# A change to a kernel

A Trainium2 kernel in raw Bass. Each change is traced through the code before it is run; then its result is given, and at the end why.

## The inputs

From the reference program:

~~~python
kernel_name = 'mk_audio_tower_d2_tok_audfeat1024_r4_10583d'
~~~

The reference program's inputs, by name, type and shape:

~~~text
x: float32 [64, 64, 256]
L0_tok_W1: float32 [1024, 256]
L0_tok_b1: float32 [256]
L0_tok_W2: float32 [256, 256]
L0_tok_b2: float32 [256]
L0_attn_w_q: float32 [256, 256]
L0_attn_w_k: float32 [256, 256]
L0_attn_w_v: float32 [256, 256]
L0_attn_w_o: float32 [256, 256]
L0_ffn_w_gate: float32 [256, 8]
L0_ffn_w_expert: float32 [256, 256]
L0_ffn_b_expert: float32 [256]
L1_attn_phazor_real: float32 [256]
L1_attn_phazor_imag: float32 [256]
L1_attn_phazor_init_real: float32 [256]
L1_attn_phazor_init_imag: float32 [256]
L1_attn_last_conv_real: float32 [256]
L1_attn_last_conv_imag: float32 [256]
L1_ffn_Wg: float32 [256, 8]
L1_ffn_W1: float32 [8, 256, 512]
L1_ffn_W2: float32 [8, 256, 512]
L1_ffn_W3: float32 [8, 512, 256]
~~~

## The kernel

This version passes the check below. Parts that the changes do not touch are left out, as marked.

~~~python
from contextlib import ExitStack
import concourse.bass as bass
from concourse import mybir
F32 = mybir.dt.float32
BF16 = mybir.dt.bfloat16
I32 = mybir.dt.int32
ALU = mybir.AluOpType
ACT = mybir.ActivationFunctionType
AX = mybir.AxisListType.X
def audio_tower_kernel(
    nc, x, W1, b1, W2, b2, w_q, w_k, w_v, w_o, w_gate, w_expert, b_expert,
    ph_re, ph_im, pi_re, pi_im, lc_re, lc_im, Wg, M1, M2, M3, out,
):
    P = 128
    B, V, T_IN = x.shape
    DM = W1.shape[1]
    CH = DM // P
    STRIDE = 8
    L = T_IN // STRIDE
    NTOK = B * L
    TILES = NTOK // P
    TS = 4
    STEPS = TILES // TS
# ... lines 24 to 26 left out
    NH = 16
# ... lines 28 to 30 left out
    E = w_gate.shape[1]
    DE = DM + E
# ... lines 33 to 37 left out
    EARLY = 2 * TS
    FIRST = TILES - TS
    FULL_EARLY, FULL = ((2 * n * P - E * (P - 1) + P - 1) // P for n in (EARLY, FIRST))
    MORE = FULL - FULL_EARLY
    HP = P // 2
    WHOLE = 2 * NTOK // P - FULL - E // 2
    REST = E + WHOLE
    SLOTS = FULL + REST
    ORDER = "TTWTTWTTWTWT"
    MIXED = FULL + len(ORDER)
    HALVED = [FULL + n for n, kind in enumerate(ORDER) if kind == "T"]
    UNCUT = [FULL + n for n, kind in enumerate(ORDER) if kind == "W"]
    COLUMN = list(range(SLOTS))
    for n, j in enumerate(HALVED + UNCUT):
        COLUMN[j] = FULL + n
    assert len(HALVED) == E
# ... lines 54 to 63 stand in the diff
        def sem(name):
            return ctx.enter_context(nc.semaphore(name))
        def part(t, lo, n):
            a = t[:]
            if len(a.shape) > 2:
                a = a.rearrange(" ".join(["p"] + [f"d{i}" for i in range(len(a.shape) - 1)]) + " -> p ("
                                + " ".join(f"d{i}" for i in range(len(a.shape) - 1)) + ")")
            return a[:, lo:lo + n]
        ident_b = sb("ident_b", [P, P], BF16)
        ident = sb("ident", [P, P])
        ones = sb("ones", [P, P])
        ones_b = sb("ones_b", [P, P], BF16)
        tri_b = sb("tri_b", [P, P], BF16)
        batch_mean = sb("batch_mean", [P, P])
        mhalf = sb("mhalf", [P, TS])
        rank_w = sb("rank_w", [P, E])
        slot_no = sb("slot_no", [P, SLOTS])
        ones_e = sb("ones_e", [P, E])
        row_no = sb("row_no", [P, P])
# ... lines 83 to 89 stand in the diff
        WE = sb("WE", [P, CH, DE])
        bias3 = sb("bias3", [P, 2, DM], BF16)
        Wgs = sb("Wgs", [P, CH, E])
# ... lines 93 to 98 left out
        H = sb("H", [P, TILES, DM])
        EO = sb("EO", [P, TS, DE])
# ... lines 101 to 112 left out
        Eb = sb("Eb", [P, 2, NH, 32])
# ... lines 114 to 136 left out
        in_row = [part(m, 0, 2 * TS * P).rearrange("p (k t m) -> p k t m", k=2, t=TS) for m in (xqT, xq, oq, oqT)]
        def slot_tiles(m, lo, n, t):
            return part(m, lo, n * t).bitcast(BF16).rearrange("p (k t a) -> p k t a", k=2, t=t)
        def table_tiles_of(m, lo, n, t):
            return part(m, lo, 2 * n * t).bitcast(BF16).rearrange("p (k t w a) -> p k t w a", k=2, t=t, w=2)
        def gate_tiles(m, lo, n, t):
            return part(m, lo, 3 * n * t).bitcast(BF16).rearrange("p (k t m a) -> p k t m a", k=2, t=t, m=3)
        def cmp_rows(lo, n):
            return part(W2s, lo, n * E).rearrange("p (a e) -> p a e", e=E)
        n0, n1 = FULL_EARLY * EARLY, MORE * FIRST
        in_slot = [slot_tiles(W2s, 0, FULL_EARLY, EARLY), slot_tiles(W2s, 0, MORE, FIRST),
                   slot_tiles(EO, 0, REST, TILES)]
        tables = [table_tiles_of(W2s, n0, FULL_EARLY, EARLY), table_tiles_of(W2s, n1, MORE, FIRST),
                  table_tiles_of(EO, REST * TILES, REST, TILES)]
        gate_table = [gate_tiles(W2s, 3 * n0, FULL_EARLY, EARLY), gate_tiles(PT, 0, MORE, FIRST),
                      gate_tiles(vtok, 0, REST, TILES)]
        cmp = [cmp_rows(6 * n0, FULL_EARLY), cmp_rows(6 * n0, MORE), cmp_rows(3 * n1, E), cmp_rows(3 * n1 + E * E, WHOLE)]
        assert 6 * n0 + E * FULL_EARLY <= CH * DM and 3 * n1 <= 6 * n0
        xrow = part(KT, 0, 2 * DM).rearrange("p (u d) -> p u d", u=2)
        xrT = part(KT, 2 * DM, 2 * DM).rearrange("p (u c n) -> p u c n", u=2, c=CH)
        actT = part(KT, 4 * DM, 2 * HID).rearrange("p (u c n) -> p u c n", u=2, c=HC)
        x4T = [m.rearrange("p (c n) -> p c n", c=CH) for m in
               [part(vtok, 0, CH * SN)] * (STEPS - 1) + [part(WT, 0, 2 * CH * SN).bitcast(F32)]]
# ... lines 160 to 166 stand in the diff
                rsb=[P, TS], am=[P, TS], sa=[P, TS], s=[P, TS], sw=[P, 4, TS]).items()}
        SB1, SD, SE = stats("in"), stats("att"), stats("ssm")
        SR = SB1
# ... lines 170 to 179 left out
        r0 = part(tmpT, 0, 8 * TS * E).rearrange("p (s t e) -> p s t e", s=8, t=TS)
# ... lines 181 to 183 left out
        mask2 = sb("mask2", [P, TILES + 1, E], BF16)
# ... lines 185 to 190 left out
        dst_high = sb("dst_high", [HP, E], I32)
# ... lines 192 to 199 left out
        psum = ctx.enter_context(nc.psum_tensor("psum", [P, 8, 512], F32))
        bank = [psum[:, i, :] for i in range(8)]
        def banks(i):
            return psum[:, i:i + 2, :].rearrange("p a b -> p (a b)")
        d_w1, d_x0, d_x1, d_w2, d_b, d_att = (
            sem(n) for n in "d_w1 d_x0 d_x1 d_w2 d_b d_att".split())
# ... lines 206 to 214 stand in the diff
            sem(n) for n in "g_const g_pow g_input_im g_turned v_state_re v_state_im".split())
        g_decay = sem("g_decay")
        v_tile, v_dst, v_ssm_added = (sem(n) for n in "v_tile v_dst v_ssm_added".split())
        v_chain, v_ask, v_batch_in, v_xq_rows, v_batch_att, v_oq_rows = (
            sem(n) for n in "v_chain v_ask v_batch_in v_xq_rows v_batch_att v_oq_rows".split())
        v_att_added, v_norm2, v_scales, v_qk, v_less_max, v_probsT = (
            sem(n) for n in "v_att_added v_norm2 v_scales v_qk v_less_max v_probsT".split())
        v_att_rows, v_abs_sum, v_ternary, v_ssm_out, v_mask = (
            sem(n) for n in "v_att_rows v_abs_sum v_ternary v_ssm_out v_mask".split())
        v_mask2, v_slot_expert, v_exp, v_gated, v_gate_in = (
            sem(n) for n in "v_mask2 v_slot_expert v_exp v_gated v_gate_in".split())
        v_logit_gap, v_norm3_in, v_norm4_in, v_columns_read, v_hot, v_row, v_src = (
            sem(n) for n in "v_logit_gap v_norm3_in v_norm4_in v_columns_read v_hot v_row v_src".split())
        v_kept, v_ffn_added, v_ranked, v_scan_in = (sem(n) for n in "v_kept v_ffn_added v_ranked v_scan_in".split())
        v_norm1_in, v_att_scale, a_norm1, a_att_quant, a_in_quant, a_norm2 = (
            sem(n) for n in "v_norm1_in v_att_scale a_norm1 a_att_quant a_in_quant a_norm2".split())
        p_abs_sum, p_ternaryT, p_layer1, p_layer2, p_batch_in, p_xqT = (
            sem(n) for n in "p_abs_sum p_ternaryT p_layer1 p_layer2 p_batch_in p_xqT".split())
        p_qkv, p_scores, p_values, p_batch_att, p_oqT, p_proj = (
            sem(n) for n in "p_qkv p_scores p_values p_batch_att p_oqT p_proj".split())
        p_norm2T, p_expert, p_places, p_places2, p_norm3T, p_ssm_rows = (
            sem(n) for n in "p_norm2T p_expert p_places p_places2 p_norm3T p_ssm_rows".split())
        p_norm4T, p_logits, p_slotT, p_up_h, p_up_g, p_actT = (
            sem(n) for n in "p_norm4T p_logits p_slotT p_up_h p_up_g p_actT".split())
        p_down, p_table = (
            sem(n) for n in "p_down p_table".split())
        a_norm3, a_norm4, a_ternaryT, a_pad, a_hidden, a_xqT = (
            sem(n) for n in "a_norm3 a_norm4 a_ternaryT a_pad a_hidden a_xqT".split())
        a_qkv, a_exp, a_oqT, a_norm2T, a_norm3T, a_norm4T = (
            sem(n) for n in "a_qkv a_exp a_oqT a_norm2T a_norm3T a_norm4T".split())
        a_pair_gate, a_gate, a_decay, a_slotT, a_silu, a_actT = (
            sem(n) for n in "a_pair_gate a_gate a_decay a_slotT a_silu a_actT".split())
        a_slot_out, a_embed, a_expert, a_k_masked, a_part = (
            sem(n) for n in "a_slot_out a_embed a_expert a_k_masked a_part".split())
        a_sorted, v_biases, a_plane, v_plane = (
            sem(n) for n in "a_sorted v_biases a_plane v_plane".split())
# ... lines 251 to 259 left out
        def delivered(j):
            return 16 * (j + 1 + sum(h <= j for h in HALVED))
# ... lines 262 to 264 left out
        LAGS = range(6)
# ... lines 266 to 268 left out
        def _(sp):
            w1_v = W1.rearrange("(v s r) d -> s v r d", s=2, r=STRIDE)
            xv = x.rearrange("b v t -> v b t")
            def load_x(i):
                s_x = (d_x0, d_x1)[i % 2]
                sp.dma_start(xin[0:64, i % 2], xv[:, SB * i:SB * (i + 1), :]).then_inc(s_x, 16)
                sp.dma_start(xin[64:128, i % 2, :, 0:T_IN - STRIDE],
                             xv[:, SB * i:SB * (i + 1), STRIDE:T_IN]).then_inc(s_x, 16)
            load_x(0)
            for s in range(2):
                sp.dma_start(W1s[64 * s:64 * s + 64], w1_v[s]).then_inc(d_w1, 16)
            for n, w in enumerate((w_q, w_k, w_v, w_o)):
                sp.dma_start(wraw[:, n, :].rearrange("p (c i) -> p c i", c=CH),
                             w.rearrange("(c p) i -> p c i", p=P)).then_inc(d_att, 16)
            sp.dma_start(W2s[:], W2.rearrange("(c p) d -> p c d", p=P)).then_inc(d_w2, 16)
            load_x(1)
            sp.dma_start(WE[:, :, 0:DM], w_expert.rearrange("(c p) d -> p c d", p=P)).then_inc(d_we, 16)
            sp.dma_start(WE[:, :, DM:], w_gate.rearrange("(c p) d -> p c d", p=P)).then_inc(d_we, 16)
            sp.dma_start(Wgs[:], Wg.rearrange("(c p) d -> p c d", p=P)).then_inc(d_we, 16)
            for i in range(2, STEPS):
                sp.wait_ge(a_plane, RH)
# ... lines 290 to 297 stand in the diff
                    sp.wait_ge(p_values, BT * i)
                for b in range(BT):
                    for t in range(TS):
                        sp.dma_start(Vx[32 * t:32 * t + 32, b, t].rearrange("k h n -> k (h n)"),
                                     vtok[32 * b:32 * b + 32, t].rearrange("k h n -> k (h n)")).then_inc(d_vp, 16)
                if i == 1:
                    sp.wait_ge(a_sorted, STEPS - 1)
                    sp.wait_ge(v_plane, (STRIDE - RH) * STEPS)
                    sp.dma_start(M3s[:], M3.rearrange("e (c p) d -> p e c d", p=P)).then_inc(d_m3, 16)
                if i == 2:
                    sp.wait_ge(p_layer1, CH * STEPS)
                    sp.dma_start(M2s[:], M2.rearrange("e (c p) h -> p e c h", p=P)).then_inc(d_moe, 16)
            sp.wait_ge(p_values, BT * STEPS)
            sp.wait_ge(p_layer2, TS * STEPS)
            sp.dma_start(M1s[:], M1.rearrange("e (c p) h -> p e c h", p=P)).then_inc(d_moe, 16)
            for i in range(STEPS):
# ... lines 314 to 324 stand in the diff
            gp = nc.gpsimd
# ... lines 326 to 338 stand in the diff
            gp.affine_select(out=tri_b[:], in_=tri_b[:], compare_op=ALU.is_ge, fill=0.0, base=0,
                             pattern=[[1, P]], channel_multiplier=-1).then_inc(g_const, 1)
# ... lines 341 to 347 stand in the diff
            gp.memset(Vx, 0.0).then_inc(g_const, 1)
            gp.iota(row_p[:], pattern=[[0, 1]], base=0, channel_multiplier=1,
# ... lines 350 to 356 stand in the diff
            asked = [0]
            def power(dst, src):
                asked[0] += 1
                pool.wait_ge(v_ask, asked[0])
                gp.tensor_tensor(dst, src, mhalf[:, 0:src.shape[-1]], ALU.pow).then_inc(g_pow, 1)
# ... lines 362 to 364 left out
            def table(a):
                return a.rearrange("p c (a l) -> p c a l", a=1).to_broadcast([P, CH, SB, L])
            def input_im(i):
                pool.wait_ge(v_scan_in, i + 1)
                wait(pool, v_ssm_out, i)
                gp.tensor_tensor(cbl(uI), cbl(xT3), table(Wi[:]), ALU.mult).then_inc(g_input_im, 1)
            def turn_re(i):
                uRs = uR[i % 2]
                pool.wait_ge(v_state_re, i + 1)
                gp.tensor_tensor(cbl(uRs), cbl(uRs), table(CT[:, :, 0:L]), ALU.mult).then_inc(g_turned, 1)
            def turn_im(i):
                pool.wait_ge(v_state_im, i + 1)
                gp.tensor_tensor(cbl(uI), cbl(uI), table(ST[:, :, 0:L]), ALU.mult).then_inc(g_turned, 1)
            for slot in range(SLOTS_OF_STEPS):
                iA, iB, iC, iD, iN, iS = (step_of(slot, lag) for lag in LAGS)
                if iA == 0:
                    pool.wait_ge(a_decay, 1)
                    gp.memset(RT, 0.0).then_inc(g_decay, 1)
# ... lines 383 to 420 left out
            def fetch(j):
                if j == 0:
                    pool.wait_ge(d_xs[0], 16)
                    pool.wait_ge(d_xs[1], 16)
                    pool.wait_ge(v_src, 1)
                if j == FULL_EARLY:
                    pool.wait_ge(d_xs[2], 16)
                    pool.wait_ge(v_src, 2)
                if j == FULL:
                    pool.wait_ge(d_xs[last], 16)
                    pool.wait_ge(v_src, 3)
                wait(pool, p_slotT, j - 1)
                rows = xs[0:(EARLY if j < FULL_EARLY else FIRST) * P, :] if j < FULL else xs
                gp.indirect_dma_start(xrow[:, j % 2, :], None, rows,
                                      bass.IndirectOffsetOnAxis(ap=src_i[:, COLUMN[j]:COLUMN[j] + 1], axis=0)
# ... lines 436 to 459 stand in the diff
                if j in HALVED:
                    gp.indirect_dma_start(to, bass.IndirectOffsetOnAxis(ap=dst_i[0:HP, n:n + 1], axis=0),
                                          yrow[0:HP, j % 4, :], None, compute_op=ALU.add).then_inc(d_deliver, 16)
                    return
                gp.indirect_dma_start(to, bass.IndirectOffsetOnAxis(ap=(src_i if j < FULL else dst_i)[:, n:n + 1], axis=0),
# ... lines 465 to 471 stand in the diff
            fetch(2)
            for j in range(SLOTS):
                split = j - 1 in HALVED
                if split:
                    deliver(j - 1)
                if j + 2 == FULL:
                    fetch(FULL)
                if j + 3 < SLOTS and not (j + 3 == FULL):
# ... lines 480 to 486 left out
                if split:
                    deliver_high(j - 1)
                elif 0 < j <= MIXED:
                    deliver(j - 1)
                elif j > MIXED + 1:
# ... lines 492 to 495 left out
        def _(act):
# ... lines 497 to 521 left out
            def exps(i, batches):
                for b in batches:
                    act.wait_ge(v_less_max, BT * i + b + 1)
                    a.activation(Eb[:, b % 2], Eb[:, b % 2], ACT.Exp).then_inc(a_exp, 1)
# ... lines 526 to 551 left out
            def expert_rows(i, tiles=range(TS)):
                wait(act, v_ffn_added, i)
                for t in tiles:
                    act.wait_ge(p_expert, TS * i + t + 1)
                    a.activation(EO[:, t, :], bank[6 + t % 2][:, 0:DE], ACT.Copy).then_inc(a_expert, 1)
# ... lines 557 to 562 left out
            for slot in range(SLOTS_OF_STEPS):
                iA, iB, iC, iD, iN, iS = (step_of(slot, lag) for lag in LAGS)
# ... lines 565 to 601 left out
                def embed(i):
                    for k in range(2):
                        act.wait_ge(p_layer2, TS * i + 2 * (k + 1))
                        r = a.activation(H[:, TS * i + 2 * k:TS * i + 2 * k + 2, :].rearrange("p t d -> p (t d)"),
# ... lines 606 to 613 left out
                if iD is not None:
                    att_columns(iD)
# ... lines 616 to 624 left out
                    embed(iA)
                if iB is not None:
                    act.wait_ge(v_scales, iB + 1)
# ... lines 628 to 634 stand in the diff
                        a.activation(qtok[:, t, :], qk[:, 0:DM], ACT.Copy, scale=SB1["sw"][:, 0, t:t + 1])
                        a.activation(ktok[:, 0, DM * t:DM * (t + 1)], qk[:, DM:2 * DM], ACT.Copy,
                                     scale=SB1["sw"][:, 1, t:t + 1])
# ... lines 638 to 651 left out
                if iD is not None:
                    wait(act, v_xq_rows, done(slot, B_LAG))
                    if iD >= NORM2_ACT:
                        norm2_rows(iD)
                    norm2_columns(iD)
# ... lines 657 to 664 stand in the diff
            def norm4_columns(i):
                act.wait_ge(p_norm4T, i + 1)
                wait(act, p_logits, i)
                a.activation(x4T[i].rearrange("p c n -> p (c n)"), banks(0), ACT.Copy).then_inc(a_norm4T, 1)
            def table_rows(n):
                act.wait_ge(v_hot, n + 1)
                a.activation(tables[n][:, :, :, 1, :], in_slot[n], ACT.Copy, scale=row_p[:, 0:1]).then_inc(a_part, 1)
# ... lines 672 to 722 left out
            def slot_out(j):
                act.wait_ge(p_down, j + 1)
                if j == 0:
                    act.wait_ge(v_gate_slot, 1)
                if j == FULL_EARLY:
                    act.wait_ge(v_gate_slot, 2)
                if j == FULL:
                    act.wait_ge(v_gate_slot, 3)
                wait(act, d_deliver, delivered(j - 4))
# ... lines 732 to 738 left out
            for j in range(SLOTS):
# ... lines 740 to 766 left out
                if j + 2 == FULL:
                    slot_rows(j + 2, u)
        @block.vector
        def _(dve):
            v = nc.vector
            chain = [0]
            def ln(ins):
                chain[0] += 1
                ins.then_inc(v_chain, 1)
                return chain[0]
            def own(n=None):
                dve.wait_ge(v_chain, chain[0] if n is None else n)
# ... lines 779 to 784 left out
            def sort_x(i):
                dve.wait_ge(a_pad, i + 1)
                wait(dve, p_layer1, CH * (i - 1))
# ... lines 788 to 794 stand in the diff
            dve.wait_ge(d_att, 64)
            v.tensor_reduce(wsum[:], wraw, AX, ALU.add, apply_absolute_value=True).then_inc(v_abs_sum, 1)
            dve.wait_ge(d_b, 48)
# ... lines 798 to 800 left out
            ln(v.tensor_tensor(bias_rest, biases, hi, ALU.subtract))
# ... lines 802 to 805 left out
            ln(v.tensor_tensor(bias_rest, bias_rest, mid, ALU.subtract))
# ... lines 807 to 929 left out
            def less_max(i, b, found):
# ... lines 931 to 933 left out
                v.tensor_tensor(Eb[:, b % 2], score_rows(b), m, ALU.subtract).then_inc(v_less_max, 1)
# ... lines 935 to 963 left out
            def top_expert(i):
# ... lines 965 to 969 left out
                v.tensor_tensor(r0[:, 2], lg0, te(m), ALU.subtract).then_inc(v_gate_in, 1)
# ... lines 971 to 973 left out
                v.tensor_tensor(mask_b[:, TS * i:TS * (i + 1), :], r0[:, 1], te(tie), ALU.is_equal).then_inc(v_mask, 1)
# ... lines 975 to 1084 left out
            def att_quant(i):
                dve.wait_ge(a_att_quant, i + 1)
                wait(dve, p_oqT, i)
                v.tensor_scalar(oq[:], O[i % 2][:], MAGIC, 127.0, ALU.subtract, ALU.min).then_inc(v_oq_rows, 1)
# ... lines 1089 to 1121 left out
            def att_rows(i):
# ... lines 1123 to 1129 left out
                for k in range(4):
                    own(sums[k])
                    r = v.tensor_tensor(O[i % 2][:, :, HB * HD * k:HB * HD * (k + 1)].rearrange("p t (h d) -> p h t d", d=HD),
                                        rows[k][:, :, :, 0:HD], recs[k].to_broadcast([P, HB, TS, HD]), ALU.mult)
                r.then_inc(v_att_rows, 1)
                dve.wait_ge(v_att_rows, i + 1)
            for slot in range(SLOTS_OF_STEPS):
                iA, iB, iC, iD, iN, iS = (step_of(slot, lag) for lag in LAGS)
                if iD is not None:
                    Oi = O[iD % 2]
# ... lines 1140 to 1150 left out
                together = iB is not None and iD is not None
                if iD is not None:
                    att_center(iD, inputs=together)
                    own()
                    scales(SD, Oi[:], [(3, 1.0)], v_att_scale)
# ... lines 1156 to 1162 stand in the diff
                if iD is not None and not together:
                    att_quant(iD)
                if iB is not None:
                    if not together:
                        mean, r_ = SB1["mv"][:, :, 0], SB1["rstd"]
                        for t_ in range(TS):
                            ln(v.tensor_scalar(x1[:, t_, :], H[:, TS * iB + t_, :], mean[:, t_:t_ + 1],
                                               r_[:, t_:t_ + 1], ALU.subtract, ALU.mult))
# ... lines 1171 to 1186 left out
                if iB is not None:
                    wait(dve, p_xqT, iB)
                    v.tensor_scalar(xq[:], x1[:], MAGIC, 127.0, ALU.subtract, ALU.min).then_inc(v_xq_rows, 1)
# ... lines 1190 to 1231 left out
            place, slot_in, row_of = (slot_of[:, n] for n in range(3))
# ... lines 1233 to 1247 left out
            def next_best(lo, n):
# ... lines 1249 to 1253 left out
                v.tensor_tensor(mask2[:, ts, :], ra[:, 0, ts], ra[:, 1, ts], ALU.add).then_inc(v_mask2, 1)
                v.tensor_tensor(rs[:, 3, ts], rs[:, 2, ts], rs[:, 0, ts], ALU.subtract).then_inc(v_logit_gap, 1)
# ... lines 1256 to 1400 left out
            def slots_hot(which, tiles, n, s):
                v.tensor_tensor(in_slot[which], kt(s[:, :, 0:tiles], n),
                                slot_no[:, 0:n].rearrange("p (k t s) -> p k t s", k=1, t=1).to_broadcast([P, 2, tiles, n]),
                                ALU.is_equal).then_inc(v_hot, 1)
# ... lines 1405 to 1413 left out
            def rows_hot(i):
                v.tensor_tensor(in_row[i], kt(row_of[:, :, TS * i:TS * (i + 1)], P),
                                row_no[:].rearrange("p (k t s) -> p k t s", k=1, t=1).to_broadcast([P, 2, TS, P]),
                                ALU.is_equal).then_inc(v_row, 1)
            def experts_of(which, lo, n, ends):
                ln(v.tensor_tensor(cmp[which][:, 0:n], eb(ends, n),
                                   slot_no[:, 0:n].rearrange("p (s a) -> p s a", a=1).to_broadcast([P, n, E]), ALU.is_le))
# ... lines 1421 to 1427 left out
            def rest_experts():
                experts_of(2, FULL, E, D_end)
                experts_of(3, FULL + E, WHOLE, W_end)
                v.tensor_scalar(exi[:, FULL:SLOTS], exf[:, FULL:SLOTS], float(E - 1), None, ALU.min
                                ).then_inc(v_slot_expert, 1)
            def token_of(z, lo, n):
                f = [src_f[:, k, lo:lo + n] for k in range(3)]
# ... lines 1435 to 1444 stand in the diff
                v.tensor_copy(dst_high[:], dst_i[HP:P, lo:lo + E]).then_inc(v_dst, 1)
            def pair_total(ts):
                return ln(v.tensor_scalar(rs[:, 7, ts], rs[:, 4, ts], 1.0, None, ALU.add))
# ... lines 1448 to 1453 left out
            def gate_left(ts):
                return ln(v.tensor_tensor(gate_rest[:, :, ts], gates[:, :, ts], gate_part[:, 0, :, ts], ALU.subtract))
            def gate_mid(ts):
                return ln(v.tensor_copy(gate_part[:, 1, :, ts], gate_rest[:, :, ts]))
            def gate_low(ts):
                return ln(v.tensor_tensor(gate_part[:, 2, :, ts], gate_rest[:, :, ts], gate_part[:, 1, :, ts], ALU.subtract))
# ... lines 1460 to 1475 left out
            def slot_gates(which, lo, n, z):
                dve.wait_ge(p_gate_table, which + 1)
                v.tensor_reduce(gate_slot[:, lo:lo + n], z[:, 0:3 * n].rearrange("p (m s) -> p s m", m=3), AX, ALU.add
                                ).then_inc(v_gate_slot, 1)
# ... lines 1480 to 1517 left out
            for j in range(FULL):
# ... lines 1519 to 1565 left out
                if j == 11:
                    dve.wait_ge(p_logits, STEPS)
                    top_two(FIRST, TS, bank[7])
                if j == 12:
                    dve.wait_ge(p_places2, 3)
                    own(ranks(FIRST, TS, bank[1]))
# ... lines 1572 to 1576 left out
                if j == 14:
                    slots_hot(2, TILES, REST, slot_in)
                    table_tiles(2, TILES, REST)
                    rows_of(0, TILES)
                    for i in range(STEPS - 1):
                        rows_hot(i)
                if j == 15:
                    rows_hot(last)
# ... lines 1585 to 1596 stand in the diff
        @block.tensor
        def _(pe):
            mm = nc.tensor.matmul
            tr = nc.tensor.transpose
            def keep_busy(n, z):
                for _ in range(n):
                    mm(z, ident_b[:], bias3[:].rearrange("p a d -> p (a d)"), start=True, stop=True)
            def layer1(i, c, lo=0, hi=STRIDE):
# ... lines 1605 to 1609 left out
                for n, r in list(enumerate(order))[lo:hi]:
                    if c == 0 and r >= RH:
                        pe.wait_ge(v_plane, (STRIDE - RH) * i + r - RH + 1)
                    elif c == 0 and i == 0:
                        pe.wait_ge(a_plane, r + 1)
                    elif c == 0 and r == 0:
                        pe.wait_ge(a_sorted, i)
                    last = mm(bank[6 + c], W1s[:, r, P * c:P * (c + 1)],
# ... lines 1618 to 1621 left out
            def layer2(i):
# ... lines 1623 to 1626 left out
                for t in range(TS):
# ... lines 1628 to 1630 left out
                    mm(z, ones_b[:], bias3[:, 0, :], start=False, stop=True).then_inc(p_layer2, 1)
# ... lines 1632 to 1732 left out
            def batch_mean_in(i, slot):
                pe.wait_ge(v_batch_in, i + 1)
                wait(pe, v_att_rows, done(slot - 1, C_LAG))
                mm(bank[2][:, 0:TS], batch_mean[:], SB1["bs"][:, 0, :], start=True, stop=True).then_inc(p_batch_in, 1)
# ... lines 1737 to 1745 left out
            def qkv(i, slot):
# ... lines 1747 to 1752 left out
                for t in range(TS):
                    wait(pe, a_qkv, TS * i + t - 1)
                    for c in range(CH):
                        mm(bank[(3, 5)[t % 2]], xqT[:, c, P * t:P * (t + 1)],
                           WT[:, c, 0:2, :].rearrange("p w d -> p (w d)"), start=(c == 0), stop=(c == CH - 1))
                    for c in range(CH):
                        last = mm(bank[(2, 4)[t % 2]][:, 0:DM], xqT[:, c, P * t:P * (t + 1)],
                                  WT[:, c, 2, :], start=(c == 0), stop=(c == CH - 1))
                    last.then_inc(p_qkv, 1)
            pe.wait_ge(g_const, 8)
            pe.wait_ge(d_x0, 32)
# ... lines 1764 to 1770 stand in the diff
            layer2(0)
            pe.wait_ge(v_ternary, 1)
            for c in range(CH):
# ... lines 1774 to 1828 left out
            for slot in range(STEPS, SLOTS_OF_STEPS):
                iA, iB, iC, iD, iN, iS = (step_of(slot, lag) for lag in LAGS)
# ... lines 1831 to 1859 left out
                if iD is not None:
# ... lines 1861 to 1864 left out
                    if iC == 2:
                        pe.wait_ge(a_expert, TS * iD)
# ... lines 1867 to 1870 left out
            def places2(n, lo, hi, counted, z):
# ... lines 1872 to 1874 left out
                mm(zt, tri_b[:], mask2[:, lo:lo + w, :], start=True, stop=False)
                for t in range(lo + w - 1):
                    here = max(t + 1, lo)
                    last = mm(zt[:, here - lo:w, :], ones_b[:], mask2[:, t:t + 1, :].to_broadcast([P, lo + w - here, E]),
                              start=False, stop=(t == lo + w - 2))
                last.then_inc(p_places2, 1)
            def slot_tables(n, tiles, width, z):
                pe.wait_ge(a_part, n + 1)
                pe.wait_ge(v_tile, n + 1)
                for t in range(tiles):
                    pe.wait_ge(v_row, (STEPS - 1 if n == 2 else 0) + t // TS + 1)
                    for k in range(2):
                        last = mm(z[:, 0:2 * width], in_row[t // TS][:, k, t % TS, :],
# ... lines 1888 to 1890 left out
            def gate_columns(n, tiles, width, z):
                pe.wait_ge(v_gate_table, n + 1)
                for t in range(tiles):
                    for k in range(2):
                        last = mm(z[:, 0:3 * width], in_row[t // TS][:, k, t % TS, :],
# ... lines 1896 to 1901 stand in the diff
            att_mean(last)
            pe.wait_ge(a_expert, TS * last)
            keep_busy(10, bank[2])
# ... lines 1905 to 1961 left out
            def slot_act(j, u):
                pe.wait_ge(v_gated, j + 1)
                if isinstance(j, int) and j == 10:
                    pe.wait_ge(v_gate_slot, 2)
# ... lines 1966 to 1968 left out
            def slot_down(j, u):
# ... lines 1970 to 1973 left out
                for c in range(HC):
                    for rows, e in parts:
                        last = mm(bank[6][rows, 0:DM], actT[:, u, c, rows], M3s[:, e, c, :].rearrange("p a d -> p (a d)"),
# ... lines 1977 to 1979 left out
            def behind_act(j):
                if j == 3:
                    logits(2, bank[7])
                if j == 4:
                    places2(1, EARLY, FIRST, 1, bank[7])
                if j == 9:
# ... lines 1986 to 1991 stand in the diff
                    pe.wait_ge(a_expert, TS * STEPS)
                    state_rows(2, late)
                if j == 1:
# ... lines 1995 to 2002 left out
                if j == 5:
                    pe.wait_ge(a_norm3T, STEPS)
                    slot_tables(1, FIRST, MORE, bank[7])
                if j == 8:
                    pe.wait_ge(v_src, 2)
                    state_rows(3, late)
                if j == 10:
                    pe.wait_ge(v_ssm_added, STEPS)
                    norm4_columns(3, late)
                if j == 11:
# ... lines 2013 to 2018 stand in the diff
                    behind_act(j)
                late_rows = isinstance(j, int) and j + 2 == FULL
                if not late_rows and (not isinstance(j, int) or j + 2 < SLOTS):
                    slot_rows(j + 2, u, loads)
                if late_rows:
                    slot_tables(2, TILES, REST, bank[1])
                if isinstance(j, int) and j + 1 == FULL_EARLY:
                    pe.wait_ge(v_slot_expert, 2)
                if isinstance(j, int) and j + 1 == FULL:
# ... lines 2028 to 2037 left out
            gate_columns(0, EARLY, FULL_EARLY, bank[1])
# ... lines 2039 to 2070 left out
~~~

## The check

Each version is built for the chip and then run in the instruction-level simulator with its race detector on. The run must end, and the outputs must be finite and agree with the reference within bounds. A version can fail by a data race, a semaphore race, a deadlock, NaN or inf, wrong values, a read of memory that it has not written, or a refusal by the build. The simulator fills memory that was never written with NaN and refuses most reads of bytes that still belong to an earlier tile.

## Change 1, to the kernel above

~~~diff
--- before.py
+++ after.py
@@ -54,10 +54,9 @@
     FAR = float(P * 1024)
     assert L == 32 and BT == TS and HD == 16 and STEPS == 4 and SLOTS % 2 == 0 and FULL % 2 == 1
     xs = nc.dram_tensor("mixture_rows_in", [NTOK, DM], F32, kind="Internal").ap()
-    acc = nc.dram_tensor("mixture_rows_out", [NTOK + P, DM], F32, kind="Internal").ap()
     out_rows = out.rearrange("b l d -> (b l) d")
     xs_tiles = xs.rearrange("(t p) d -> p t d", p=P)
-    acc_tiles = acc[0:NTOK, :].rearrange("(t p) d -> p t d", p=P)
+    out_tiles = out_rows.rearrange("(t p) d -> p t d", p=P)
     with ExitStack() as ctx:
         def sb(name, shape, dt=F32):
             return ctx.enter_context(nc.sbuf_tensor(name, shape, dt))
@@ -83,7 +82,8 @@
         row_p = sb("row_p", [P, 1])
         tile_no = sb("tile_no", [P, 2, TILES])
         expert_no = sb("expert_no", [P, E])
-        unread = sb("unread", [P, 2])
+        unread = sb("unread", [P, 1])
+        spare_no = sb("spare_no", [P, 1], BF16)
         W2s = sb("W2s", [P, CH, DM])
         b1c = sb("b1c", [P, CH])
         WT = sb("WT", [P, CH, 4, DM], BF16)
@@ -160,7 +160,11 @@
         N3_of = [N3[:]] * (STEPS - 2) + [part(m, 0, TS * DM).rearrange("p (t d) -> p t d", t=TS) for m in (QT, Eb)]
         sil = part(QT, 0, 2 * HID).rearrange("p (u n) -> p u n", u=2)
         yrow = part(O[0], 0, 4 * DM).rearrange("p (u d) -> p u d", u=4)
-        zeros = part(EO, 0, DM)
+        spare_hot = part(Eb, 0, E * HP).bitcast(BF16).rearrange("p (e r) -> p e r", e=E)
+        spare_high = part(Eb, E * HP, 2 * E).rearrange("p (k e) -> p k e", k=2)
+        spare_used = part(Eb, E * HP + 2 * E, 2 * E).rearrange("p (e h) -> p e h", h=2)
+        spare_rank = part(Eb, E * HP + 4 * E, 2 * E)
+        spare_free = part(Eb, E * HP + 6 * E, E).bitcast(BF16)
         def stats(n):
             return {k: sb(f"{k}_{n}", s) for k, s in dict(
                 st=[P, TS, 6], mv=[P, TS, 2], ve=[P, TS], rstd=[P, TS], bs=[P, 2, TS], bv=[P, 2, TS], bve=[P, TS],
@@ -206,9 +210,10 @@
         d_we, d_vec, d_moe, d_m3, d_vp = (
             sem(n) for n in "d_we d_vec d_moe d_m3 d_vp".split())
         d_xs = [sem(f"d_xs{i}") for i in range(STEPS)]
-        d_copied, d_fetch0, d_fetch1, d_deliver, d_zero = (
-            sem(n) for n in "d_copied d_fetch0 d_fetch1 d_deliver d_zero".split())
-        d_acc = [sem(f"d_acc{i}") for i in range(STEPS)]
+        d_fetch0, d_fetch1, d_deliver = (sem(n) for n in "d_fetch0 d_fetch1 d_deliver".split())
+        v_spare_free, p_spare_rank, v_spare_hot, p_spare = (
+            sem(n) for n in "v_spare_free p_spare_rank v_spare_hot p_spare".split())
+        d_rows = [sem(f"d_rows{i}") for i in range(STEPS)]
         v_gate_table, v_gate_slot, p_gate_table = (
             sem(n) for n in "v_gate_table v_gate_slot p_gate_table".split())
         g_const, g_pow, g_input_im, g_turned, v_state_re, v_state_im = (
@@ -290,8 +295,7 @@
                 wait(sp, a_sorted, i - 2)
                 sp.wait_ge(v_plane, (STRIDE - RH) * (i - 1))
                 load_x(i)
-            sp.wait_ge(g_const, 20)
-            sp.dma_start(acc[NTOK:NTOK + P, :], zeros).then_inc(d_zero, 16)
+            sp.wait_ge(g_const, 19)
             for i in range(STEPS):
                 sp.wait_ge(a_qkv, TS * (i + 1))
                 if i > 0:
@@ -314,11 +318,7 @@
                 sp.wait_ge(a_norm4, TS * (i + 1))
                 sp.dma_start(xs_tiles[:, TS * i:TS * (i + 1), :], X4[i]).then_inc(d_xs[i], 16)
                 sp.wait_ge(v_ssm_added, i + 1)
-                sp.dma_start(acc_tiles[:, TS * i:TS * (i + 1), :], H[:, TS * i:TS * (i + 1), :]).then_inc(d_acc[i], 16)
-            sp.wait_ge(d_deliver, delivered(MIXED - 1))
-            sp.dma_start(out_rows.rearrange("(p r) d -> p (r d)", p=P),
-                         acc[0:NTOK, :].rearrange("(p r) d -> p (r d)", p=P)).then_inc(d_copied, 16)
-            sp.wait_ge(d_copied, 16)
+                sp.dma_start(out_tiles[:, TS * i:TS * (i + 1), :], H[:, TS * i:TS * (i + 1), :]).then_inc(d_rows[i], 16)
             sp.wait_ge(d_deliver, delivered(SLOTS - 1))
         @block.gpsimd
         def _(pool):
@@ -326,13 +326,13 @@
             gp.iota(row_no[:], pattern=[[1, P]], base=0, channel_multiplier=0,
                     allow_small_or_imprecise_dtypes=True).then_inc(g_const, 1)
             for t, v in ((ident_b, 0.0), (ident, 0.0), (tri_b, 1.0), (batch_mean, 1.0 / L), (ones_e, 1.0),
-                         (ones, 1.0), (ones_b, 1.0), (mhalf, -0.5), (mask2, 0.0), (zeros, 0.0)):
-                gp.memset(t if t is zeros else t[:], v).then_inc(g_const, 1)
+                         (ones, 1.0), (ones_b, 1.0), (mhalf, -0.5), (mask2, 0.0)):
+                gp.memset(t[:], v).then_inc(g_const, 1)
             gp.iota(rank_w[:], pattern=[[-1, E]], base=E, channel_multiplier=0,
                     allow_small_or_imprecise_dtypes=True).then_inc(g_const, 1)
             gp.iota(slot_no[:], pattern=[[1, SLOTS]], base=0, channel_multiplier=0,
                     allow_small_or_imprecise_dtypes=True).then_inc(g_const, 1)
-            pool.wait_ge(g_const, 13)
+            pool.wait_ge(g_const, 12)
             for t in (ident_b, ident):
                 gp.affine_select(out=t[:], in_=t[:], compare_op=ALU.not_equal, fill=1.0, base=0,
                                  pattern=[[-1, P]], channel_multiplier=1).then_inc(g_const, 1)
@@ -341,7 +341,7 @@
             bm = batch_mean[:].rearrange("p (a b) -> p a b", b=L)
             gp.affine_select(out=bm, in_=bm, compare_op=ALU.is_ge, fill=0.0, base=0,
                              pattern=[[-L, BT], [0, L]], channel_multiplier=1).then_inc(g_const, 1)
-            pool.wait_ge(g_const, 17)
+            pool.wait_ge(g_const, 16)
             gp.affine_select(out=bm, in_=bm, compare_op=ALU.is_ge, fill=0.0, base=L - 1,
                              pattern=[[L, BT], [0, L]], channel_multiplier=-1).then_inc(g_const, 1)
             gp.memset(vtok[:], 1.0).then_inc(g_const, 1)
@@ -350,7 +350,7 @@
                     allow_small_or_imprecise_dtypes=True).then_inc(g_const, 1)
             gp.iota(tile_no[:], pattern=[[0, 2], [P, TILES]], base=P, channel_multiplier=0,
                     allow_small_or_imprecise_dtypes=True).then_inc(g_const, 1)
-            gp.iota(unread[:], pattern=[[-NTOK, 2]], base=NTOK + P, channel_multiplier=1,
+            gp.iota(unread[:], pattern=[[0, 1]], base=P, channel_multiplier=1,
                     allow_small_or_imprecise_dtypes=True).then_inc(g_const, 1)
             gp.iota(expert_no[:], pattern=[[1, E]], base=0, channel_multiplier=0,
                     allow_small_or_imprecise_dtypes=True).then_inc(g_const, 1)
@@ -436,24 +436,19 @@
                                       ).then_inc((d_fetch0, d_fetch1)[j % 2], 16)
             def deliver(j):
                 if j == 0:
-                    pool.wait_ge(d_acc[0], 16)
-                    pool.wait_ge(d_acc[1], 16)
+                    pool.wait_ge(d_rows[0], 16)
+                    pool.wait_ge(d_rows[1], 16)
                 if j == FULL_EARLY:
-                    pool.wait_ge(d_acc[2], 16)
+                    pool.wait_ge(d_rows[2], 16)
                 if j < FULL_EARLY:
-                    to = acc[0:EARLY * P, :]
+                    to = out_rows[0:EARLY * P, :]
                 elif j < FULL:
-                    to = acc[0:FIRST * P, :]
-                elif j < MIXED:
-                    to = acc
+                    to = out_rows[0:FIRST * P, :]
                 else:
                     to = out_rows
                 if j == FULL:
-                    pool.wait_ge(d_acc[last], 16)
-                    pool.wait_ge(d_zero, 16)
+                    pool.wait_ge(d_rows[last], 16)
                     pool.wait_ge(v_dst, 2)
-                if j == MIXED:
-                    pool.wait_ge(d_copied, 16)
                 pool.wait_ge(a_slot_out, j + 1)
                 wait(pool, d_deliver, delivered(j - 1))
                 n = COLUMN[j]
@@ -465,7 +460,7 @@
                                       yrow[:, j % 4, :], None, compute_op=ALU.add).then_inc(d_deliver, 16)
             def deliver_high(j):
                 pool.wait_ge(d_deliver, delivered(j) - 16)
-                gp.indirect_dma_start(acc, bass.IndirectOffsetOnAxis(ap=dst_high[:, COLUMN[j] - FULL:COLUMN[j] - FULL + 1], axis=0),
+                gp.indirect_dma_start(out_rows, bass.IndirectOffsetOnAxis(ap=dst_high[:, COLUMN[j] - FULL:COLUMN[j] - FULL + 1], axis=0),
                                       yrow[HP:P, j % 4, :], None, compute_op=ALU.add).then_inc(d_deliver, 16)
             fetch(0)
             fetch(1)
@@ -628,7 +623,7 @@
                     wait(act, v_qk, iB)
                     wait(act, d_vp, 16 * BT * TS * iB)
                     if iB == 0:
-                        act.wait_ge(g_const, 19)
+                        act.wait_ge(g_const, 18)
                     for t in range(TS):
                         act.wait_ge(p_qkv, TS * iB + t + 1)
                         qk = bank[(3, 5)[t % 2]]
@@ -657,8 +652,6 @@
                 if iB == 3:
                     keys_masked(iB)
                 if iD is not None:
-                    if iD == 0:
-                        act.wait_ge(d_zero, 16)
                     expert_rows(iD)
                 if iB is not None and not (iB == 3):
                     keys_masked(iB)
@@ -788,7 +781,7 @@
                 for r in range(RH, STRIDE):
                     v.tensor_copy(xr[:, i % 2, r], xin_r[:, i % 2, r]).then_inc(v_plane, 1)
             sort_x(0)
-            dve.wait_ge(g_const, 17)
+            dve.wait_ge(g_const, 16)
             ln(v.tensor_reduce(head_sum[:], ident[:].rearrange("p (b d) -> p b d", d=HD), AX, ALU.add))
             own()
             ln(v.tensor_reduce(head_mask[:], head_sum[:].rearrange("p (n h) -> p h n", h=2), AX, ALU.add))
@@ -1156,7 +1149,7 @@
                 elif iB is not None:
                     batch_var()
                 if iN is not None and (iN <= 1):
-                    dve.wait_ge(g_const, 24)
+                    dve.wait_ge(g_const, 23)
                     top_expert(iN)
                 if iC is not None:
                     minus_max_pair(iC, 0)
@@ -1435,10 +1428,31 @@
                 ln(v.tensor_reduce(f[1], z[:, 0:2 * n].rearrange("p (w s) -> p s w", w=2), AX, ALU.add))
                 own()
                 v.tensor_scalar(src_i[:, lo:lo + n], f[1], -float(P), 0.0, ALU.add, ALU.max).then_inc(v_src, 1)
-            def rest_targets(z, lo, n):
+            def spare_tokens():
+                hot = in_slot[2][:, :, 0, 0:E]
+                late_row = row_of[:, :, 0:1].to_broadcast([P, 2, E])
+                ln(v.scalar_tensor_tensor(spare_high, late_row, HP - 0.5, hot, ALU.is_ge, ALU.mult))
+                ln(v.tensor_tensor(spare_used[:, :, 0], hot[:, 0], hot[:, 1], ALU.add))
+                ln(v.tensor_copy(spare_no[:], unread[:]))
+                own()
+                own(ln(v.tensor_tensor(spare_used[:, :, 1], spare_high[:, 0], spare_high[:, 1], ALU.add)))
+                own(ln(v.tensor_tensor(spare_used[:, :, 0], spare_used[:, :, 0], spare_used[:, :, 1], ALU.subtract)))
+                v.tensor_scalar(spare_free, spare_used.rearrange("p e h -> p (e h)"), -1.0, 1.0, ALU.mult, ALU.add
+                                ).then_inc(v_spare_free, 1)
+            def spare_ranked(z):
+                dve.wait_ge(p_spare_rank, 1)
+                own(ln(v.tensor_tensor(spare_rank, z, spare_free, ALU.mult)))
+                v.tensor_tensor(spare_hot.rearrange("p e (h r) -> p (e h) r", h=2),
+                                spare_rank.rearrange("p (s a) -> p s a", a=1).to_broadcast([P, 2 * E, HP]),
+                                row_no[:, 1:HP + 1].rearrange("p (s a) -> p s a", s=1).to_broadcast([P, 2 * E, HP]),
+                                ALU.is_equal).then_inc(v_spare_hot, 1)
+            def rest_targets(z, lo, n, spare):
                 f = [src_f[:, k, lo:lo + n] for k in range(3)]
-                for k, (s, w) in enumerate(((0, E), (E, n - E))):
-                    ln(v.tensor_scalar(f[2][:, s:s + w], z[:, s:s + w], 0.5, unread[:, k:k + 1], ALU.is_lt, ALU.mult))
+                ln(v.tensor_scalar(f[2][:, E:n], z[:, E:n], 0.5, unread[:, 0:1], ALU.is_lt, ALU.mult))
+                dve.wait_ge(p_spare, 1)
+                ln(v.tensor_copy(spare_rank[:, 0:E], spare))
+                own()
+                ln(v.scalar_tensor_tensor(f[2][:, 0:E], z[:, 0:E], 0.5, spare_rank[:, 0:E], ALU.is_lt, ALU.mult))
                 own()
                 v.scalar_tensor_tensor(dst_i[:, lo:lo + n], f[1], -float(P), f[2], ALU.add, ALU.add).then_inc(v_dst, 1)
                 dve.wait_ge(v_dst, 1)
@@ -1585,12 +1599,14 @@
                     rest_experts()
                     dve.wait_ge(p_table, 3)
                     token_of(bank[1], FULL, REST)
-                    rest_targets(bank[1], FULL, REST)
                 if j == 16:
                     gates_of(3, slice(FIRST, TILES))
                     gate_tables(2, TILES, REST)
+                    spare_tokens()
             slot_gate(FULL, 1)
             slot_gates(2, FULL, REST, bank[7])
+            spare_ranked(bank[7][:, 3 * REST:3 * REST + 2 * E])
+            rest_targets(bank[1], FULL, REST, bank[7][:, 3 * REST + 2 * E:3 * REST + 3 * E])
             with dve.Fori(0, REST // 2) as t_:
                 slot_gate(2 * t_ + FULL + 1, 0)
                 slot_gate(2 * t_ + FULL + 2, 1)
@@ -1764,7 +1780,7 @@
             for _ in range(52):
                 mm(bank[2][:, 0:P], ones_b[:], ones_b[:], start=True, stop=True)
             layer1(0, 0)
-            pe.wait_ge(g_const, 19)
+            pe.wait_ge(g_const, 18)
             pe.wait_ge(v_abs_sum, 1)
             mm(bank[2][:, 0:4], ones[:], wsum[:], start=True, stop=True).then_inc(p_abs_sum, 1)
             layer1(0, 1)
@@ -1896,6 +1912,14 @@
                                   gate_table[n][:, k, t].rearrange("p w a -> p (w a)"),
                                   start=(t == 0 and k == 0), stop=(t == tiles - 1 and k == 1))
                 last.then_inc(p_gate_table, 1)
+            def spare_ranks(z):
+                pe.wait_ge(v_spare_free, 1)
+                mm(z, tri_b[:], spare_free, start=True, stop=True).then_inc(p_spare_rank, 1)
+            def spare_rows(z):
+                pe.wait_ge(v_spare_hot, 1)
+                for e in range(E):
+                    r = mm(z[:, e:e + 1], spare_hot[:, e, :], spare_no[:], start=True, stop=True)
+                r.then_inc(p_spare, 1)
             last = STEPS - 1
             pe.wait_ge(v_att_rows, STEPS)
             state_rows(0, bank[4:6])
@@ -1986,6 +2010,8 @@
                     gate_columns(1, FIRST, MORE, bank[4])
                 if j == 11:
                     logits(3, bank[7])
+                if j == FULL:
+                    spare_ranks(bank[7][:, 3 * REST:3 * REST + 2 * E])
             def behind_up(j):
                 if j == 0:
                     pe.wait_ge(v_gate_slot, 1)
@@ -2013,6 +2039,8 @@
                     places2(2, FIRST, TILES, 1, bank[1])
                 if j == 16:
                     gate_columns(2, TILES, REST, bank[7])
+                if j == FULL:
+                    spare_rows(bank[7][:, 3 * REST + 2 * E:3 * REST + 3 * E])
             def slot_step(j, u, loads):
                 slot_act(j, u)
                 if isinstance(j, int):
~~~

### Trace

1. Hunks in order.
- DRAM `acc` goes; `out_tiles` views `out`.
- `unread` becomes [P,1]; `spare_no` [P,1] BF16 is new.
- `zeros` (in EO) goes; five `spare_*` views of `Eb` come.
- Semaphores `d_copied`, `d_zero`, `d_acc` go; `d_rows` and four spare semaphores come.
- SP: `g_const` 20→19, zero DMA and final copy removed, H stored to `out_tiles`.
- Pool: one memset fewer, waits 13→12 and 17→16, `unread` iota changed, every deliver targets `out_rows`.
- ACT: wait 19→18; `d_zero` wait removed.
- DVE: 17→16, 24→23; `spare_tokens`, `spare_ranked`, new `rest_targets`, moved to after `slot_gates(2, ...)`.
- PE: 19→18; `spare_ranks` and `spare_rows` write bank 7, called at j == FULL.

2. Sizes. ORDER holds eight T and four W, so E = 8. TS = STEPS = 4 gives TILES = 16 and NTOK = 2048. FULL_EARLY = (2048−1016+127)//128 = 9; FULL = 2183//128 = 17; WHOLE = 32−17−4 = 11; REST = 19; SLOTS = 36; MIXED = 29.

3. `g_const` counts. `row_no` 1, nine memsets to 10, `rank_w` 11, `slot_no` 12: the wait at 12 fits. ident pair 14, `tri_b` 15, first `bm` 16: the wait at 16 fits. Second `bm` 17, `vtok` 18, `Vx` 19, `row_p` 20, `tile_no` 21, `unread` 22, `expert_no` 23. SP needs Vx (19), ACT and PE wait at 18, DVE at 23. PE's unchanged `pe.wait_ge(g_const, 8)` still means `ones_b`: the removed memset was the last of the list.

4. Could removing `act.wait_ge(d_zero, 16)` expose EO? It kept `expert_rows` from overwriting the zeros before their DMA. Neither the memset nor the DMA remains, so it has nothing to protect.

5. DRAM order on `out`. `deliver(0)` waits `d_rows[0]` and `[1]`, and its slice is rows 0:1024. `deliver(9)` waits `d_rows[2]` with rows 0:1536, disjoint from step 3's store to rows 1536:2048. `deliver(17)` waits `d_rows[last]`. Each deliver waits `delivered(j - 1)`, and `deliver_high` waits `delivered(j) - 16`, so accumulates never overlap. SP's closing wait is `delivered(SLOTS - 1)`.

6. Are destination indices unique within one halved DMA? The Trainium skill's DMA page says a repeated index loses an addend. For slot e and half h, `spare_free[p]` is 1 when token p of tile 0 is not in that half. A half has 64 rows, so at least 64 of 128 tokens are free. `tri_b` keeps column ≥ partition, so the matmul gives inclusive ranks. `row_no[:, 1:HP + 1]` is 1..64, so row r takes the (r+1)-th free token. `spare_no` is 128..255, exact in bf16, and the −P of `dst_i` makes it 0..127. Filled rows keep f[2] = 0. Halved columns are FULL..FULL+7, matching `hot`'s 0:E. An unfilled W column takes token p on row p, as before. The values close.

7. Eb space. 2·16·32 = 1024 words. `spare_hot` is 0:512, high 512:528, used 528:544, rank 544:560, free 560:568, holding 16 bf16. No overlap. `N3_of[3]` also lies in Eb; DVE passed `p_logits, STEPS` at j == 11, downstream of that step's norm3 transposes, before `spare_tokens` at 16. Uses in omitted lines cannot be checked.

8. Operands. `rest_targets` copies `spare` from PSUM into `spare_rank` before the op whose other tensor is `z` in PSUM, so only one PSUM tensor input remains. Both matmul operands are bf16. DVE dependencies pass through `own()`; the overwrite of `spare_rank` follows `p_spare`.

9. Deadlock at j = 17? DVE finishes `slot_gates`, then waits `p_spare_rank`; PE needs only `v_spare_free` from j == 16. PE then waits `v_spare_hot`, after which DVE gets `p_spare` and raises `v_dst` to 2 for `deliver(17)`. `fetch(19)` is issued at Pool j = 16, before `deliver(17)`. ACT's `slot_out(17)` gets `v_gate_slot` 3 before the spare waits. The printed lines hold no cycle, given a Python-int step 17 on PE, which DVE's separate `slot_gate(FULL, 1)` matches; the call itself is left out.

10. Bank 7. `gate_columns(2, ...)` at j == 16 writes columns 0:57, and DVE reads them in `slot_gates(2, FULL, REST, bank[7])`. `spare_ranks` writes columns 57:73 and `spare_rows` 73:81. Can the first new write meet that read? DVE order is `spare_tokens` (v_spare_free = 1), `slot_gate(FULL, 1)` (the v_gated = 18 that PE awaits), `slot_gates` (reads bank 7, v_gate_slot = 3), `spare_ranked`. PE in step 17 runs `slot_act`, waiting `pe.wait_ge(v_gated, j + 1)` = 18, then `behind_act(17)`: `pe.wait_ge(v_spare_free, 1)` and the matmul. Both waits are met before `slot_gates` starts.

11. Is another order available? `v_gate_slot` at 3 is awaited by ACT in `slot_out`, not by PE in the printed part. `slot_act` waits that semaphore only at j == 10, for value 2. Three lines of `slot_act` are omitted and not guessed at. On the printed lines, the TensorE write to bank 7 is unordered with the VectorE read of bank 7, over all 128 partitions. Disjoint columns do not help: the Trainium skill's PSUM page states that two engines on one bank and quadrant collide whatever the columns, and that guarding goes by bank.

12. Remaining bank-7 traffic: `spare_rows` waits `v_spare_hot`, which follows both DVE reads, so it is ordered. DVE reads its result after `p_spare`. The later read of `bank[1]` depends on slot-step banks partly left out; no printed write to bank 1 follows `slot_tables(2, ...)` at j = 15.

13. Counts, destinations, space and waits close. The one open fault is the bank 7 overlap: `spare_ranks` is released before `slot_gates` has read the bank. It is an ordering fault in the program, though in time the act transposes may let the short read end first. Forecast: a race report on PSUM bank 7, with doubt over whether disjoint columns are judged by bank.

Verdict before the run: it fails with a data race (chance of passing: 42 in 100).

### Result

The version failed with a data race.

~~~text
PsumBankConflict: PSUM bank conflict (core 0): PE WRITE(psum) and the earlier DVE READ(psum) both use PSUM bank 7, partitions 0-31, and nothing orders them: the earlier instruction is DVE instruction #861 and engine PE is only synchronized with DVE instructions through #860.
Prior Instruction I-2948 : DVE TensorReduce wait:S[p_gate_table]>=3 out=[dt.float32@gate_slot_set+17:[[36, 128], [1, 19]]] in=[dt.float32@psum_set+3584:[[4096, 128], [1, 19], [19, 3]]] op=AluOpType.add axis=AxisListType.X  update:S[v_gate_slot]++1
Current Instruction I-6305 :  PE Matmult wait:S[v_spare_free]>=1 out=[dt.float32@psum_set+3641:[[4096, 128], [1, 16]]] in=[dt.bfloat16@Eb_set+1120:[[2048, 128], [1, 16]], dt.bfloat16@tri_b_set:[[128, 128], [1, 128]]] start_tensor_calc=True stop_tensor_calc=True tile_size=(128, 128) tile_position=(0, 0)  update:S[p_spare_rank]++1
~~~

## Trying a fix

Steps 10 and 11 found this fault. DVE #861, the TensorReduce reading `psum_set+3584`, is `slot_gates(2, FULL, REST, bank[7])`; the Matmult at 3641, 57 columns on, is `spare_ranks`. Its `v_spare_free` wait covers nothing later; only `v_gate_slot` at 3 marks that read as done.

~~~diff
--- before.py
+++ after.py
@@ -1915,4 +1915,5 @@
             def spare_ranks(z):
                 pe.wait_ge(v_spare_free, 1)
+                pe.wait_ge(v_gate_slot, 3)
                 mm(z, tri_b[:], spare_free, start=True, stop=True).then_inc(p_spare_rank, 1)
             def spare_rows(z):
~~~

The third `v_gate_slot` increment comes with completion of the reported read, so the bank 7 write now follows it. No cycle appears: `slot_gates` needs only `p_gate_table` at 3, which PE raised at step 16, and `slot_gate(FULL, 1)` precedes it. `spare_rows` already waits for `v_spare_hot`. No count or space changes. What remains is a hidden second fault, such as a left-out user of Eb or a later write to bank 1; that risk is moderate. Chance of passing: 83 in 100.

The patched version passed the check.

The passing run confirms that the added `pe.wait_ge(v_gate_slot, 3)` cures the race without a deadlock; the patched version was not run on a chip. It gives up the overlap of the rank matmul with the gate reduce. `spare_rows` needs no mend. "only `v_gate_slot` at 3 marks that read as done" is too strong: `v_spare_hot` also follows the read, but it needs `p_spare_rank`, which `spare_ranks` itself raises.

## Why change 1 failed

The deciding rule, in the message and on the Trainium skill's PSUM page, goes by bank and quadrant, so disjoint columns do not separate the two. The read by `slot_gates` stands in the passing kernel too. There no printed PE write to bank 7 follows `gate_columns(2, TILES, REST, bank[7])`, so nothing in the printed lines can meet it.

A chip is exposed too: the page says such an overlap raises `PSUM_COLLISION` and corrupts reads. Whether the timings meet on a chip was not run.

The trace in hindsight. Steps 10 and 11 decided it, and they hold. The doubt in step 13 over whether disjoint columns are judged by bank is settled for the checker: they are. Step 9 rested on left-out calls for PE's step 17; the message shows the `spare_ranks` matmul in the program. Step 7's doubt about omitted Eb uses and step 12's about bank 1 gave no fault in the patched version, which keeps the Eb views and the late read of bank 1, and passes. The trace named no second fault, and the passing run showed none.

To carry over. When a new matmul is put into unused columns of a PSUM bank, list the VectorE and ScalarE reads and writes of that bank, in the quadrants that the matmul writes, that should come before it. For each of these engines, check that a wait of the matmul, or one earlier in the TensorE queue, is met only by the last of those accesses or by something ordered after it. An increment issued before that access, such as `v_spare_free` here, does not order it. The accesses that should come later must wait for the matmul.
